# Chunked causal linear attention and ternary gated feed-forward with layer norms

A Trainium2 kernel in raw Bass, and a series of changes to it. Each change is traced through the code, then its result is given.

The kernel runs causal linear attention over 32 chunks of 128 tokens, then a gated feed-forward layer with ternary weights over 8 blocks of 512 tokens, with a residual and a layer norm after each. The sync engine issues the DMAs, the tensor engine does matmuls and transposes, the scalar and vector engines evacuate PSUM and split operands into high and low parts, and the gpsimd engine computes small statistics. Each engine runs its own program, mostly hardware loops with some iterations written out before or after them. PSUM holds four `state` and four `work` tensors of one bank each; `state` carries the running key-value sums in attention and the down projection in the feed-forward part, whose `res`, `silu_u`, `h32` and `hT` buffers reuse the `phase_a` space. Dependencies between engines are counting semaphores, most with a threshold computed from the chunk, block or tile index.

## The inputs

The reference program's inputs, by name, type and shape:

~~~text
L0_attn_x: float32 [1, 4096, 512]
L0_attn_Wq: float32 [512, 512]
L0_attn_Wk: float32 [512, 512]
L0_attn_Wv: float32 [512, 512]
L0_attn_Wg: float32 [512, 512]
L0_attn_Wp: float32 [512, 512]
L0_ffn_W_up: float32 [2048, 512]
L0_ffn_W_gate: float32 [2048, 512]
L0_ffn_W_down: float32 [512, 2048]
~~~

## The kernel

This version passes the check below.

~~~python
from contextlib import ExitStack
import numpy as np
import concourse.bass as bass
import concourse.mybir as mybir
from concourse.alu_op_type import AluOpType as ALU
ACT = mybir.ActivationFunctionType
AX = mybir.AxisListType
F32 = mybir.dt.float32
F32R = mybir.dt.float32r
F16 = mybir.dt.float16
I32 = mybir.dt.int32
P = 128
TOKENS, D, E = 4096, 512, 2048
KT = D // P
ET = E // P
CHUNKS = TOKENS // P
UNROLL = 4
BLOCK = 512
BLOCKS = TOKENS // BLOCK
TT = BLOCK // P
PIECE = 1024
MATS = 3
PIECES = MATS * D * E // (P * PIECE)
PER_MAT = PIECES // MATS
PER_STEP = PIECES // UNROLL
ROW_SCALE = 64.0
W_SCALE = 256.0
H_SCALE = 8.0
RMS_EPS = float(np.finfo(np.float32).eps)
LN_EPS = 1e-5
QUANT_EPS = 1e-8
EXPONENT_BITS = 0x7F800000
K_, Q_, G_, V_, OUT_ = range(5)
def at(i, p):
    i = i + p // UNROLL
    p = p % UNROLL
    return i * UNROLL + p, i * 2 + p // 2, i, p
def build(nc, x, w_attn, w_ffn, out):
    ctx = ExitStack()
    phase_a = ExitStack()
    def sem(name):
        return ctx.enter_context(nc.semaphore(name))
    def sb(name, shape, dt, where=ctx):
        return where.enter_context(nc.sbuf_tensor(name, shape, dt))
    y_dram = nc.dram_tensor("y_dram", (CHUNKS, P, D), F32, kind="Internal").ap()
    yh_dram = nc.dram_tensor("yh_dram", (CHUNKS, P, D), F16, kind="Internal").ap()
    yl_dram = nc.dram_tensor("yl_dram", (CHUNKS, P, D), F16, kind="Internal").ap()
    codes = sb("codes", [P, MATS * ET, D], F16)
    yT = [sb(f"yT{b}", [P, 2, KT, BLOCK], F16) for b in range(2)]
    ffn_scale = sb("ffn_scale", [P, 16], F32)
    asum = sb("asum", [P, PIECES], F32)
    thr = sb("thr", [P, PIECES], F32)
    nthr = sb("nthr", [P, PIECES], F32)
    minus_half = sb("minus_half", [P, PER_MAT], F32)
    ln = sb("ln", [P, 2, 2], F32)
    stats = sb("stats", [P, 6], F32)
    rstd = sb("rstd", [P, 2], F32)
    ln2 = sb("ln2", [P, TT, 2], F32)
    stats2 = sb("stats2", [P, TT, 6], F32)
    rstd2 = sb("rstd2", [P, TT], F32)
    w_proj = sb("w_proj", [P, 4, 2, KT, D], F16, phase_a)
    w_out = [sb(f"w_out_{n}", [P, KT, D], F32R, phase_a) for n in ("hi", "lo")]
    stage = sb("stage", [P, 4, PIECE], F32, phase_a)
    below = sb("below", [P, PIECE], F16, phase_a)
    kv = [sb(f"kv_{n}", [P, KT, D], F32R, phase_a) for n in ("hi", "lo")]
    x32 = sb("x32", [P, UNROLL, D], F32, phase_a)
    xn = sb("xn", [P, 2, D], F16, phase_a)
    xnT = sb("xnT", [P, 2, 2, KT, P], F16, phase_a)
    q32 = sb("q32", [P, D], F32, phase_a)
    k32 = sb("k32", [P, D], F32, phase_a)
    v32 = sb("v32", [P, D], F32, phase_a)
    qT = [sb(f"qT_{n}", [P, KT, P], F32R, phase_a) for n in ("hi", "lo")]
    kT = [sb(f"kT_{n}", [P, KT, P], F32R, phase_a) for n in ("hi", "lo")]
    kN = [sb(f"kN_{n}", [P, D], F32R, phase_a) for n in ("hi", "lo")]
    vN = [sb(f"vN_{n}", [P, D], F32R, phase_a) for n in ("hi", "lo")]
    sT32 = sb("sT32", [P, P], F32, phase_a)
    sT = [sb(f"sT_{n}", [P, P], F32R, phase_a) for n in ("hi", "lo")]
    gate_t = sb("gate_t", [P, D], F32, phase_a)
    og32 = sb("og32", [P, D], F32, phase_a)
    ogT = [sb(f"ogT_{n}", [P, KT, P], F32R, phase_a) for n in ("hi", "lo")]
    u32 = sb("u32", [P, D], F32, phase_a)
    y32 = sb("y32", [P, D], F32, phase_a)
    yhl = sb("yhl", [P, 2, D], F16, phase_a)
    squares = sb("squares", [P, D], F16, phase_a)
    junk = sb("junk", [P, PIECE], F16, phase_a)
    causal = sb("causal", [P, P], F32, phase_a)
    ident = sb("ident", [P, P], F32, phase_a)
    wmax = sb("wmax", [P, 4], F32, phase_a)
    wmax_all = sb("wmax_all", [P, 4], F32, phase_a)
    wpow = sb("wpow", [P, 4], F32, phase_a)
    winv = sb("winv", [P, 4], F32, phase_a)
    wscale = sb("wscale", [P, 4], F32, phase_a)
    wunscale = sb("wunscale", [P, 4], F32, phase_a)
    msum = sb("msum", [P, 4], F32, phase_a)
    msum_all = sb("msum_all", [P, 4], F32, phase_a)
    ssq = sb("ssq", [P, 2], F32, phase_a)
    rms = sb("rms", [P, 2], F32, phase_a)
    phase_a.close()
    def raw_weight(n):
        return codes[:, 8 * n:8 * n + 8, :].bitcast(F32).rearrange("p a b -> p (a b)")
    res = [sb(f"res{b}", [P, TT, D], F32) for b in range(2)]
    silu_u = sb("silu_u", [P, 2, BLOCK], F32)
    h32 = sb("h32", [P, BLOCK], F32)
    hT = [sb(f"hT_{n}", [P, 2, BLOCK], F16) for n in ("hi", "lo")]
    state = [ctx.enter_context(nc.psum_tensor(f"state{t}", [P, D], F32)) for t in range(4)]
    work = [ctx.enter_context(nc.psum_tensor(f"work{t}", [P, D], F32)) for t in range(4)]
    USES = 10
    TQ, TK, PK, SC, PQ, OO, TOG, PG, WP, PV = range(USES)
    def bank(p, use):
        return work[(USES * p + use) % 4]
    def bank_of(p, end):
        return (lambda use: state[{TQ: 0, TK: 1, SC: 2, OO: 3, TOG: 0, WP: 1}[use]]) if end else (lambda use: bank(p, use))
    consts_ready = sem("consts_ready")
    passed = sem("passed")
    fill_done = sem("fill_done")
    w_loaded = [sem(f"w_loaded{n}") for n in range(5)]
    wmax_ready, wmax_all_ready = sem("wmax_ready"), sem("wmax_all_ready")
    small = sem("small")
    whi_ready, wlo_ready, w_out_ready = sem("whi_ready"), sem("wlo_ready"), sem("w_out_ready")
    piece_loaded = [sem(f"piece_loaded{s}") for s in range(4)]
    abs_done, msum_ready, msum_all_ready, thr_ready = (sem(n) for n in ("abs_done", "msum_ready", "msum_all_ready", "thr_ready"))
    below_ready, piece_coded = sem("below_ready"), sem("piece_coded")
    x_loaded = [sem(f"x_loaded{s}") for s in range(UNROLL)]
    ssq_ready, ms_ready, rms_ready = sem("ssq_ready"), sem("ms_ready"), sem("rms_ready")
    xhi_ready, xlo_ready = sem("xhi_ready"), sem("xlo_ready")
    xT_loaded = [sem(f"xT_loaded{s}") for s in range(2)]
    pk_done, pq_done, pg_done, pv_done = (sem(n) for n in ("pk_done", "pq_done", "pg_done", "pv_done"))
    k_ready, q_ready, g_ready, v_ready = (sem(n) for n in ("k_ready", "q_ready", "g_ready", "v_ready"))
    tq_done, tk_done, tog_done = (sem(n) for n in ("tq_done", "tk_done", "tog_done"))
    qThi_ready, qTlo_ready = sem("qThi_ready"), sem("qTlo_ready")
    kThi_ready, kTlo_ready = sem("kThi_ready"), sem("kTlo_ready")
    ogThi_ready, ogTlo_ready = sem("ogThi_ready"), sem("ogTlo_ready")
    kNhi_ready, kNlo_ready = sem("kNhi_ready"), sem("kNlo_ready")
    vNhi_ready, vNlo_ready = sem("vNhi_ready"), sem("vNlo_ready")
    s_done, s_masked, shi_ready, slo_ready = (sem(n) for n in ("s_done", "s_masked", "shi_ready", "slo_ready"))
    o_done, og_ready = sem("o_done"), sem("og_ready")
    state_done, kvhi_ready, kvlo_ready = sem("state_done"), sem("kvhi_ready"), sem("kvlo_ready")
    wp_done, u_ready = sem("wp_done"), sem("u_ready")
    stats_ready, mv_ready, vareps_ready, rstd_ready = (sem(n) for n in ("stats_ready", "mv_ready", "vareps_ready", "rstd_ready"))
    y_ready, yhi_ready, ylo_ready = sem("y_ready"), sem("yhi_ready"), sem("ylo_ready")
    y_stored = sem("y_stored")
    yT_loaded = [sem(f"yT_loaded{b}") for b in range(2)]
    res_loaded = [sem(f"res_loaded{b}") for b in range(2)]
    up_done, gate_done, down_done = sem("up_done"), sem("gate_done"), sem("down_done")
    silu_ready, h_ready, hhi_ready, hlo_ready = (sem(n) for n in ("silu_ready", "h_ready", "hhi_ready", "hlo_ready"))
    z_read, stats2_ready, mv2_ready, vareps2_ready, rstd2_ready = (
        sem(n) for n in ("z_read", "stats2_ready", "mv2_ready", "vareps2_ready", "rstd2_ready"))
    out_ready = sem("out_ready")
    out_stored = [sem(f"out_stored{b}") for b in range(2)]
    block = ctx.enter_context(nc.Block())
    def carry(engine):
        engine.sem_inc(passed, 1)
    @block.sync
    def _(sp):
        def load_weight(n):
            sp.dma_start(raw_weight(n), w_attn[n]).then_inc(w_loaded[n], 16)
        def load_x(i, p):
            c, _, _, slot = at(i, p)
            sp.dma_start(x32[:, slot, :], x[c]).then_inc(x_loaded[slot], 16)
        def load_piece(t, slot):
            sp.dma_start(stage[:, slot, :], w_ffn[t]).then_inc(piece_loaded[slot], 16)
        def transpose_x(i, p):
            c, _, _, slot = at(i, p)
            sp.wait_ge(xhi_ready, c + 1)
            carry(sp)
            sp.dma_start(xnT[:, slot % 2, 0], xn[:, 0, :], transpose=True).then_inc(xT_loaded[slot % 2], 16)
            sp.wait_ge(xlo_ready, c + 1)
            carry(sp)
            sp.dma_start(xnT[:, slot % 2, 1], xn[:, 1, :], transpose=True).then_inc(xT_loaded[slot % 2], 16)
        def store_y(i, p):
            c, _, _, _ = at(i, p)
            sp.wait_ge(y_ready, c + 1)
            carry(sp)
            sp.dma_start(y_dram[c], y32[:]).then_inc(y_stored, 16)
            sp.wait_ge(yhi_ready, c + 1)
            carry(sp)
            sp.dma_start(yh_dram[c], yhl[:, 0, :]).then_inc(y_stored, 16)
            sp.wait_ge(ylo_ready, c + 1)
            carry(sp)
            sp.dma_start(yl_dram[c], yhl[:, 1, :]).then_inc(y_stored, 16)
        def load_transposed(b, slot):
            for part, src in enumerate((yh_dram, yl_dram)):
                sp.dma_start(yT[slot][:, part], src[bass.ts(b, TT)].rearrange("t p d -> (t p) d"),
                             transpose=True).then_inc(yT_loaded[slot], 16)
        def load_rows(b, slot):
            sp.dma_start(res[slot][:], y_dram[bass.ts(b, TT)].rearrange("t p d -> p t d")).then_inc(res_loaded[slot], 16)
        def store_block(b, slot):
            sp.wait_ge(out_ready, TT * (b + 1))
            carry(sp)
            sp.dma_start(out[bass.ts(b, TT)].rearrange("t p d -> p t d"), res[slot][:]).then_inc(out_stored[slot], 16)
        def step(i, p, first=False, summing=False, coding=False, last=False):
            c, _, _, _ = at(i, p)
            if summing:
                for t in range(PER_STEP * p, PER_STEP * (p + 1)):
                    if t >= 4:
                        sp.wait_ge(abs_done, t - 3)
                    load_piece(t, t % 4)
            if coding:
                if p == 0:
                    sp.wait_ge(abs_done, PIECES)
                sp.wait_ge(piece_coded, c - UNROLL + 1)
                carry(sp)
                load_piece(c - UNROLL, p)
            if last and p == 1:
                sp.wait_ge(y_stored, 48 * (CHUNKS - UNROLL))
                load_transposed(0, 0)
                load_transposed(1, 1)
            if not first:
                store_y(i, p - 1)
            if not (last and p >= 2):
                sp.wait_ge(pv_done, c + 1)
                carry(sp)
                transpose_x(i, p + 2)
            if not last:
                sp.wait_ge(u_ready, c + 1)
                carry(sp)
                load_x(i, p + UNROLL)
        load_x(0, 0)
        load_weight(K_)
        load_weight(Q_)
        load_x(0, 1)
        transpose_x(0, 0)
        load_weight(G_)
        load_weight(V_)
        load_weight(OUT_)
        load_x(0, 2)
        load_x(0, 3)
        transpose_x(0, 1)
        for p in range(UNROLL):
            step(0, p, first=p == 0, summing=True)
        with sp.Fori(1, CHUNKS // UNROLL - 1) as i:
            for p in range(UNROLL):
                step(i, p, coding=True)
        for p in range(UNROLL):
            step(CHUNKS // UNROLL - 1, p, last=True)
        store_y(CHUNKS // UNROLL - 1, UNROLL - 1)
        sp.wait_ge(y_stored, 48 * CHUNKS)
        load_rows(0, 0)
        load_rows(1, 1)
        with sp.Fori(0, BLOCKS // 2 - 1) as i:
            for s in range(2):
                b = i * 2 + s
                store_block(b, s)
                load_transposed(b + 2, s)
                sp.wait_ge(out_stored[s], 16 * (i + 1))
                carry(sp)
                load_rows(b + 2, s)
        store_block(BLOCKS - 2, 0)
        for tt in range(TT):
            sp.wait_ge(out_ready, TT * (BLOCKS - 1) + tt + 1)
            sp.dma_start(out[TT * (BLOCKS - 1) + tt], res[1][:, tt, :]).then_inc(out_stored[1], 16)
        sp.wait_ge(out_stored[0], 16 * (BLOCKS // 2))
        sp.wait_ge(out_stored[1], 16 * (BLOCKS // 2 - 1 + TT))
    @block.tensor
    def _(pe):
        PARTS = ((0, 0), (0, 1), (1, 0))
        def project(i, p, which, use, done):
            _, _, _, slot = at(i, p)
            dst = bank(p - 1, use)
            for k in range(KT):
                for n, (a, b) in enumerate(PARTS):
                    mm = pe.matmul(dst[:], xnT[:, slot % 2, a, k, :], w_proj[:, which, b, k, :],
                                   start=n == 0 and k == 0, stop=n == 2 and k == KT - 1)
            mm.then_inc(done, 1)
        def transposes(dst, src, done):
            for k in range(KT):
                mm = pe.transpose(dst[:, k * P:(k + 1) * P], src[:, k * P:(k + 1) * P], ident[:])
            mm.then_inc(done, 1)
        def split_product(dst, lhs, rhs, start, stop):
            for n, (a, b) in enumerate(PARTS):
                mm = pe.matmul(dst, lhs[a], rhs[b], start=start and n == 0, stop=stop and n == 2, skip_group_check=True)
            return mm
        def tiles(t, n):
            return [t[0][:, n, :], t[1][:, n, :]]
        def step(i, p, first=False, last=False):
            c, _, _, _ = at(i, p)
            end = last and p == UNROLL - 1
            my = bank_of(p, end)
            if end:
                pe.wait_ge(kvlo_ready, KT * c)
            elif first:
                pe.wait_ge(k_ready, 1)
            else:
                pe.wait_ge(ogTlo_ready, c)
            pe.wait_ge(q_ready, c + 1)
            transposes(my(TQ), q32, tq_done)
            pe.wait_ge(k_ready, c + 1)
            if not end:
                pe.wait_ge(g_ready, c + 1)
            transposes(my(TK), k32, tk_done)
            if not first:
                pe.wait_ge(u_ready, c)
            if end:
                pe.wait_ge(yT_loaded[0], 32)
                expand(0, 0, 0, UP)
            else:
                _, c2, _, slot = at(i, p + 1)
                pe.wait_ge(xT_loaded[slot % 2], 32 * (c2 + 1))
                project(i, p + 1, K_, PK, pk_done)
            pe.wait_ge(qTlo_ready, c + 1)
            pe.wait_ge(kTlo_ready, c + 1)
            if not end:
                pe.wait_ge(v_ready, c + 1)
            for k in range(KT):
                mm = split_product(my(SC)[:, 0:P], tiles(kT, k), tiles(qT, k), k == 0, k == KT - 1)
            mm.then_inc(s_done, 1)
            if end:
                pe.wait_ge(ogTlo_ready, c)
                pe.wait_ge(piece_coded, UNROLL + PIECES)
                expand(0, 0, 0, GATE)
            else:
                project(i, p + 1, Q_, PQ, pq_done)
            pe.wait_ge(slo_ready, c + 1)
            pe.wait_ge(vNlo_ready, c + 1)
            mm = split_product(my(OO)[:], [sT[0][:], sT[1][:]], [vN[0][:], vN[1][:]], True, first)
            if not first:
                pe.wait_ge(kvlo_ready, KT * c)
                for k in range(KT):
                    mm = split_product(my(OO)[:], tiles(qT, k), tiles(kv, k), False, k == KT - 1)
            mm.then_inc(o_done, 1)
            if end:
                pe.wait_ge(v_ready, c + 1)
                expand(0, 0, 1, UP)
            else:
                pe.wait_ge(kNlo_ready, c + 1)
                for t in range(KT):
                    split_product(state[t][:], [part[:, t * P:(t + 1) * P] for part in kN], [vN[0][:], vN[1][:]],
                                  first, True).then_inc(state_done, 1)
                pe.wait_ge(k_ready, c + 2)
            pe.wait_ge(og_ready, c + 1)
            transposes(my(TOG), og32, tog_done)
            if end:
                pe.wait_ge(g_ready, c + 1)
                expand(0, 0, 1, GATE)
            else:
                project(i, p + 1, G_, PG, pg_done)
                pe.wait_ge(q_ready, c + 2)
            pe.wait_ge(ogTlo_ready, c + 1)
            if first:
                pe.wait_ge(w_out_ready, 1)
            for k in range(KT):
                mm = split_product(my(WP)[:], tiles(ogT, k), tiles(w_out, k), k == 0, k == KT - 1)
            mm.then_inc(wp_done, 1)
            if not end:
                project(i, p + 1, V_, PV, pv_done)
        UP, GATE = 0, 1
        def expand(b, slot, t, which):
            dst, done = (work[t % 2], up_done) if which == UP else (work[2 + t % 2], gate_done)
            for k in range(KT):
                for part in range(2):
                    mm = pe.matmul(dst[:], codes[:, which * ET + t, k * P:(k + 1) * P], yT[slot][:, part, k, :],
                                   start=part == 0 and k == 0, stop=part == 1 and k == KT - 1)
            mm.then_inc(done, 1)
        pe.wait_ge(consts_ready, 3)
        pe.wait_ge(xT_loaded[0], 32)
        for n, (which, use, done) in enumerate(((K_, PK, pk_done), (Q_, PQ, pq_done), (G_, PG, pg_done), (V_, PV, pv_done))):
            pe.wait_ge(wlo_ready, n + 1)
            project(0, 0, which, use, done)
        for p in range(UNROLL):
            step(0, p, first=p == 0)
        with pe.Fori(1, CHUNKS // UNROLL - 1) as i:
            for p in range(UNROLL):
                step(i, p)
        for p in range(UNROLL):
            step(CHUNKS // UNROLL - 1, p, last=True)
        def contract(b, t):
            if t == 0:
                pe.wait_ge(z_read, TT * (b + 1))
            pe.wait_ge(hlo_ready, b * ET + t + 1)
            for part in range(2):
                for tt in range(TT):
                    mm = pe.matmul(state[tt][:], hT[part][:, t % 2, tt * P:(tt + 1) * P], codes[:, 2 * ET + t, :],
                                   start=t == 0 and part == 0, stop=t == ET - 1 and part == 1, skip_group_check=True)
            mm.then_inc(down_done, 1)
        def ffn_block(b, b2, slot, last=False):
            for t in range(ET):
                ahead = (t + 2) % ET
                if not (last and ahead < 2):
                    nb, nslot = (b, slot) if t < ET - 2 else (b + 1, 1 - slot)
                    if t == ET - 2:
                        pe.wait_ge(yT_loaded[1 - slot], 32 * (b2 + slot + 1))
                    pe.wait_ge(h_ready, nb * ET + ahead + 1)
                    expand(nb, nslot, ahead, UP)
                    expand(nb, nslot, ahead, GATE)
                contract(b, t)
        with pe.Fori(0, BLOCKS // 2 - 1) as i:
            for s in range(2):
                ffn_block(i * 2 + s, i, s)
        ffn_block(BLOCKS - 2, BLOCKS // 2 - 1, 0)
        ffn_block(BLOCKS - 1, BLOCKS // 2 - 1, 1, last=True)
    @block.scalar
    def _(act):
        def square_x(i, p):
            c, _, c4, slot = at(i, p)
            act.wait_ge(x_loaded[slot], 16 * (c4 + 1))
            act.wait_ge(ssq_ready, c)
            act.activation(squares[:], x32[:, slot, :], ACT.Square, accum_out=ssq[:, slot % 2:slot % 2 + 1]).then_inc(ssq_ready, 1)
        def norm_x(i, p):
            c, c2, _, slot = at(i, p)
            act.wait_ge(rms_ready, c + 1)
            if not (isinstance(c, int) and c == 0):
                pc, pc2, _, pslot = at(i, p - 1)
                act.wait_ge(xT_loaded[pslot % 2], 32 * (pc2 + 1))
            act.activation(xn[:, 0, :], x32[:, slot, :], ACT.Copy, scale=rms[:, slot % 2:slot % 2 + 1]).then_inc(xhi_ready, 1)
        def project_k(c, p):
            act.wait_ge(pk_done, c + 1)
            act.wait_ge(kNlo_ready, c)
            act.activation(k32[:], bank(p - 1, PK)[:], ACT.Silu, scale=wunscale[:, K_:K_ + 1]).then_inc(k_ready, 1)
        def project_q(c, p):
            act.wait_ge(pq_done, c + 1)
            act.activation(q32[:], bank(p - 1, PQ)[:], ACT.Silu, scale=wunscale[:, Q_:Q_ + 1]).then_inc(q_ready, 1)
        def project_g(c, p):
            act.wait_ge(pg_done, c + 1)
            act.wait_ge(og_ready, c)
            act.activation(gate_t[:], bank(p - 1, PG)[:], ACT.Tanh, scale=wunscale[:, G_:G_ + 1]).then_inc(g_ready, 1)
        def project_v(c, p):
            act.wait_ge(pv_done, c + 1)
            act.wait_ge(vNlo_ready, c)
            act.activation(v32[:], bank(p - 1, PV)[:], ACT.Silu, scale=wunscale[:, V_:V_ + 1]).then_inc(v_ready, 1)
        def sum_pieces(p, third):
            n = PER_STEP // 3
            for t in range(PER_STEP * p + n * third, PER_STEP * p + n * (third + 1)):
                act.wait_ge(piece_loaded[t % 4], 16 * (t // 4 + 1))
                act.wait_ge(abs_done, t)
                act.activation(junk[:], stage[:, t % 4, :], ACT.Abs, accum_out=asum[:, t:t + 1]).then_inc(abs_done, 1)
        def step(i, p, summing=False, last=False):
            c, _, _, _ = at(i, p)
            nxt = not (last and p == UNROLL - 1)
            my = bank_of(p, not nxt)
            act.wait_ge(tq_done, c + 1)
            act.activation(qT[0][:], my(TQ)[:].rearrange("p (k t) -> p k t", k=KT), ACT.Copy).then_inc(qThi_ready, 1)
            act.wait_ge(tk_done, c + 1)
            act.activation(kT[0][:], my(TK)[:].rearrange("p (k t) -> p k t", k=KT), ACT.Copy).then_inc(kThi_ready, 1)
            if not (last and p >= 2):
                square_x(i, p + 2)
            if summing:
                sum_pieces(p, 0)
            if nxt:
                project_k(c + 1, p + 1)
            if not (last and p >= 2):
                norm_x(i, p + 2)
            if nxt:
                project_q(c + 1, p + 1)
            if summing:
                sum_pieces(p, 1)
            act.wait_ge(tog_done, c + 1)
            act.activation(ogT[0][:], my(TOG)[:].rearrange("p (k t) -> p k t", k=KT), ACT.Copy).then_inc(ogThi_ready, 1)
            if nxt:
                for t in range(KT):
                    act.wait_ge(state_done, KT * c + t + 1)
                    act.activation(kv[0][:, t, :], state[t][:], ACT.Copy).then_inc(kvhi_ready, 1)
                project_g(c + 1, p + 1)
                if summing:
                    sum_pieces(p, 2)
                project_v(c + 1, p + 1)
        def split_weight(n):
            src = raw_weight(n)
            act.wait_ge(w_loaded[n], 16)
            if n < OUT_:
                act.wait_ge(small, 5 * (n + 1))
                act.activation(w_proj[:, n, 0].rearrange("p k d -> p (k d)"), src, ACT.Copy,
                               scale=wscale[:, n:n + 1]).then_inc(whi_ready, 1)
            else:
                act.activation(w_out[0][:].rearrange("p k d -> p (k d)"), src, ACT.Copy).then_inc(whi_ready, 1)
        square_x(0, 0)
        norm_x(0, 0)
        square_x(0, 1)
        split_weight(K_)
        split_weight(Q_)
        norm_x(0, 1)
        project_k(0, 0)
        split_weight(G_)
        project_q(0, 0)
        split_weight(V_)
        project_g(0, 0)
        split_weight(OUT_)
        project_v(0, 0)
        for p in range(UNROLL):
            step(0, p, summing=True)
        with act.Fori(1, CHUNKS // UNROLL - 1) as i:
            for p in range(UNROLL):
                step(i, p)
        for p in range(UNROLL):
            step(CHUNKS // UNROLL - 1, p, last=True)
        act.wait_ge(small, 30)
        def tile(b, t):
            n = b * ET + t
            act.wait_ge(up_done, n + 1)
            act.wait_ge(h_ready, n + 1)
            act.activation(silu_u[:, t % 2, :], work[t % 2][:], ACT.Silu, scale=ffn_scale[:, 0:1]).then_inc(silu_ready, 1)
            act.wait_ge(h_ready, n + 3)
            if not (isinstance(n, int) and n < 2):
                act.wait_ge(down_done, n - 1)
            act.activation(hT[0][:, t % 2, :], h32[:], ACT.Copy).then_inc(hhi_ready, 1)
        for t in range(ET):
            tile(0, t)
        with act.Fori(1, BLOCKS) as b:
            for t in range(ET):
                tile(b, t)
    @block.vector
    def _(dve):
        def small_done(n):
            dve.wait_ge(small, n)
        def largest_weight(n):
            dve.wait_ge(w_loaded[n], 16)
            dve.tensor_reduce(wmax[:, n:n + 1], raw_weight(n), AX.X, ALU.max, apply_absolute_value=True).then_inc(wmax_ready, 1)
        def scale_of_weight(n):
            col = slice(n, n + 1)
            dve.wait_ge(wmax_all_ready, n + 1)
            dve.tensor_scalar(wmax_all[:, col], wmax_all[:, col], 2.0 ** -100, None, ALU.max).then_inc(small, 1)
            small_done(5 * n + 1)
            dve.tensor_scalar(wpow[:, col].bitcast(I32), wmax_all[:, col].bitcast(I32), EXPONENT_BITS, None,
                              ALU.bitwise_and).then_inc(small, 1)
            small_done(5 * n + 2)
            dve.reciprocal(winv[:, col], wpow[:, col]).then_inc(small, 1)
            small_done(5 * n + 3)
            dve.tensor_scalar(wscale[:, col], winv[:, col], W_SCALE, None, ALU.mult).then_inc(small, 1)
            dve.tensor_scalar(wunscale[:, col], wpow[:, col], (0.5 if n == G_ else 1.0) / (W_SCALE * ROW_SCALE), None,
                              ALU.mult).then_inc(small, 1)
        def split_weight(n):
            dve.wait_ge(whi_ready, n + 1)
            dve.scalar_tensor_tensor(out=w_proj[:, n, 1].rearrange("p k d -> p (k d)"), in0=raw_weight(n),
                                     scalar=wscale[:, n:n + 1], in1=w_proj[:, n, 0].rearrange("p k d -> p (k d)"),
                                     op0=ALU.mult, op1=ALU.subtract).then_inc(wlo_ready, 1)
        def norm_x(i, p):
            c, _, _, slot = at(i, p)
            dve.wait_ge(xhi_ready, c + 1)
            dve.scalar_tensor_tensor(out=xn[:, 1, :], in0=x32[:, slot, :], scalar=rms[:, slot % 2:slot % 2 + 1],
                                     in1=xn[:, 0, :], op0=ALU.mult, op1=ALU.subtract).then_inc(xlo_ready, 1)
        def split_k(c):
            dve.wait_ge(k_ready, c + 1)
            dve.tensor_copy(kN[0][:], k32[:]).then_inc(kNhi_ready, 1)
            dve.wait_ge(kNhi_ready, c + 1)
            dve.tensor_tensor(kN[1][:], k32[:], kN[0][:].bitcast(F32), ALU.subtract).then_inc(kNlo_ready, 1)
        def split_v(c):
            dve.wait_ge(v_ready, c + 1)
            dve.tensor_copy(vN[0][:], v32[:]).then_inc(vNhi_ready, 1)
            dve.wait_ge(vNhi_ready, c + 1)
            dve.tensor_tensor(vN[1][:], v32[:], vN[0][:].bitcast(F32), ALU.subtract).then_inc(vNlo_ready, 1)
        def low_of(dst, src, hi, hi_ready, value, done):
            dve.wait_ge(hi_ready, value)
            dve.tensor_tensor(dst, src, hi.bitcast(F32), ALU.subtract).then_inc(done, 1)
        def store_norm(i, p):
            c, _, _, _ = at(i, p)
            dve.wait_ge(rstd_ready, c + 1)
            dve.wait_ge(y_stored, 48 * c)
            dve.tensor_scalar(y32[:], u32[:], ln[:, 0, 0:1], rstd[:, 0:1], ALU.subtract, ALU.mult).then_inc(y_ready, 1)
            dve.wait_ge(y_ready, c + 1)
            dve.tensor_scalar(yhl[:, 0, :], y32[:], ROW_SCALE, None, ALU.mult).then_inc(yhi_ready, 1)
            dve.wait_ge(yhi_ready, c + 1)
            dve.scalar_tensor_tensor(out=yhl[:, 1, :], in0=y32[:], scalar=ROW_SCALE, in1=yhl[:, 0, :],
                                     op0=ALU.mult, op1=ALU.subtract).then_inc(ylo_ready, 1)
        def step(i, p, first=False, coding=False, last=False):
            c, _, _, _ = at(i, p)
            nxt = not (last and p == UNROLL - 1)
            my = bank_of(p, not nxt)
            low_of(qT[1][:], my(TQ)[:].rearrange("p (k t) -> p k t", k=KT), qT[0][:], qThi_ready, c + 1, qTlo_ready)
            low_of(kT[1][:], my(TK)[:].rearrange("p (k t) -> p k t", k=KT), kT[0][:], kThi_ready, c + 1, kTlo_ready)
            dve.wait_ge(s_done, c + 1)
            dve.tensor_tensor(sT32[:], my(SC)[:, 0:P], causal[:], ALU.mult).then_inc(s_masked, 1)
            dve.wait_ge(s_masked, c + 1)
            dve.tensor_copy(sT[0][:], sT32[:]).then_inc(shi_ready, 1)
            dve.wait_ge(shi_ready, c + 1)
            dve.tensor_tensor(sT[1][:], sT32[:], sT[0][:].bitcast(F32), ALU.subtract).then_inc(slo_ready, 1)
            if not first:
                store_norm(i, p - 1)
            if coding:
                dve.wait_ge(piece_loaded[p], 16 * (PER_STEP + i))
                if p == 0:
                    dve.wait_ge(thr_ready, 1)
                dve.wait_ge(piece_coded, c)
                piece = c - UNROLL
                dve.tensor_scalar(below[:], stage[:, p, :], nthr[:, bass.ts(piece, 1)], None, ALU.is_lt).then_inc(below_ready, 1)
                dve.wait_ge(below_ready, piece + 1)
                dve.scalar_tensor_tensor(out=codes[:, bass.ts(piece, 2), :].rearrange("p a b -> p (a b)"),
                                         in0=stage[:, p, :], scalar=thr[:, bass.ts(piece, 1)], in1=below[:],
                                         op0=ALU.is_gt, op1=ALU.subtract).then_inc(piece_coded, 1)
            if not (last and p >= 2):
                norm_x(i, p + 2)
            dve.wait_ge(o_done, c + 1)
            dve.scalar_tensor_tensor(out=og32[:], in0=gate_t[:], scalar=1.0, in1=my(OO)[:],
                                     op0=ALU.add, op1=ALU.mult).then_inc(og_ready, 1)
            low_of(ogT[1][:], my(TOG)[:].rearrange("p (k t) -> p k t", k=KT), ogT[0][:], ogThi_ready, c + 1, ogTlo_ready)
            if nxt:
                for t in range(KT):
                    low_of(kv[1][:, t, :], state[t][:], kv[0][:, t, :], kvhi_ready, KT * c + t + 1, kvlo_ready)
                split_k(c + 1)
            dve.wait_ge(wp_done, c + 1)
            dve.scalar_tensor_tensor(out=u32[:], in0=my(WP)[:], scalar=0.5, in1=x32[:, p % UNROLL, :],
                                     op0=ALU.mult, op1=ALU.add).then_inc(u_ready, 1)
            dve.wait_ge(u_ready, c + 1)
            dve.bn_stats(stats[:], u32[:]).then_inc(stats_ready, 1)
            dve.wait_ge(stats_ready, c + 1)
            carry(dve)
            dve.bn_aggr(ln[:, 0, :], stats[:]).then_inc(mv_ready, 1)
            if nxt:
                split_v(c + 1)
        def thresholds():
            dve.wait_ge(abs_done, PIECES)
            dve.tensor_reduce(msum[:, 0:MATS], asum[:].rearrange("p (m j) -> p m j", m=MATS), AX.X, ALU.add).then_inc(msum_ready, 1)
            dve.wait_ge(msum_all_ready, 1)
            dve.tensor_scalar(ffn_scale[:, 0:MATS], msum_all[:, 0:MATS], 1.0 / (D * E), QUANT_EPS, ALU.mult, ALU.add).then_inc(small, 1)
            small_done(21)
            for m in range(MATS):
                dve.tensor_scalar(nthr[:, m * PER_MAT:(m + 1) * PER_MAT], minus_half[:], ffn_scale[:, m:m + 1], None,
                                  ALU.mult).then_inc(small, 1)
            small_done(24)
            dve.tensor_scalar(thr[:], nthr[:], -1.0, None, ALU.mult).then_inc(thr_ready, 1)
            dve.reciprocal(ffn_scale[:, 5:6], ffn_scale[:, 0:1]).then_inc(small, 1)
            dve.tensor_tensor(ffn_scale[:, 6:7], ffn_scale[:, 0:1], ffn_scale[:, 1:2], ALU.mult).then_inc(small, 1)
            small_done(26)
            dve.tensor_scalar(ffn_scale[:, 3:4], ffn_scale[:, 5:6], 1.0 / (H_SCALE * ROW_SCALE), None, ALU.mult).then_inc(small, 1)
            dve.tensor_tensor(ffn_scale[:, 7:8], ffn_scale[:, 6:7], ffn_scale[:, 2:3], ALU.mult).then_inc(small, 1)
            small_done(28)
            dve.tensor_scalar(ffn_scale[:, 4:5], ffn_scale[:, 7:8], H_SCALE, None, ALU.mult).then_inc(small, 1)
            dve.tensor_scalar(ffn_scale[:, 0:1], ffn_scale[:, 0:1], 1.0 / ROW_SCALE, None, ALU.mult).then_inc(small, 1)
        dve.sem_inc(z_read, TT)
        dve.sem_inc(h_ready, 2)
        dve.sem_inc(piece_coded, UNROLL)
        dve.memset(minus_half[:], -0.5).then_inc(consts_ready, 1)
        largest_weight(K_)
        norm_x(0, 0)
        scale_of_weight(K_)
        largest_weight(Q_)
        split_weight(K_)
        scale_of_weight(Q_)
        largest_weight(G_)
        split_weight(Q_)
        norm_x(0, 1)
        scale_of_weight(G_)
        largest_weight(V_)
        split_weight(G_)
        scale_of_weight(V_)
        split_k(0)
        split_weight(V_)
        split_v(0)
        dve.wait_ge(consts_ready, 3)
        for p in range(UNROLL):
            step(0, p, first=p == 0)
        thresholds()
        with dve.Fori(1, CHUNKS // UNROLL - 1) as i:
            for p in range(UNROLL):
                step(i, p, coding=True)
        for p in range(UNROLL):
            step(CHUNKS // UNROLL - 1, p, last=True)
        def tile(b, t):
            n = b * ET + t
            dve.wait_ge(silu_ready, n + 1)
            dve.wait_ge(gate_done, n + 1)
            dve.wait_ge(hlo_ready, n)
            dve.scalar_tensor_tensor(out=h32[:], in0=silu_u[:, t % 2, :], scalar=ffn_scale[:, 3:4], in1=work[2 + t % 2][:],
                                     op0=ALU.mult, op1=ALU.mult).then_inc(h_ready, 1)
            dve.wait_ge(hhi_ready, n + 1)
            dve.tensor_tensor(hT[1][:, t % 2, :], h32[:], hT[0][:, t % 2, :], ALU.subtract).then_inc(hlo_ready, 1)
        def residual(b, b2, slot):
            dve.wait_ge(res_loaded[slot], 16 * (b2 + 1))
            dve.wait_ge(down_done, ET * (b + 1))
            for tt in range(TT):
                dve.scalar_tensor_tensor(out=res[slot][:, tt, :], in0=state[tt][:], scalar=ffn_scale[:, 4:5],
                                         in1=res[slot][:, tt, :], op0=ALU.mult, op1=ALU.add).then_inc(z_read, 1)
        def norm_stats(b, slot):
            for tt in range(TT):
                dve.wait_ge(z_read, TT * (b + 1) + tt + 1)
                dve.bn_stats(stats2[:, tt, :], res[slot][:, tt, :]).then_inc(stats2_ready, 1)
            for tt in range(TT):
                dve.wait_ge(stats2_ready, TT * b + tt + 1)
                carry(dve)
                bn = dve.bn_aggr(ln2[:, tt, :], stats2[:, tt, :])
            bn.then_inc(mv2_ready, 1)
        def norm_out(b, slot):
            dve.wait_ge(rstd2_ready, b + 1)
            for tt in range(TT):
                dve.tensor_scalar(res[slot][:, tt, :], res[slot][:, tt, :], ln2[:, tt, 0:1], rstd2[:, tt:tt + 1],
                                  ALU.subtract, ALU.mult).then_inc(out_ready, 1)
        def ffn_block(b, b2, slot, first=False):
            for t in range(ET):
                tile(b, t)
                if first and t == 1:
                    store_norm(CHUNKS // UNROLL - 1, UNROLL - 1)
                if not first:
                    if t == 1:
                        residual(b - 1, b2 - (1 - slot), 1 - slot)
                    if t == 2:
                        norm_stats(b - 1, 1 - slot)
                    if t == 4:
                        norm_out(b - 1, 1 - slot)
        ffn_block(0, 0, 0, first=True)
        ffn_block(1, 0, 1)
        with dve.Fori(1, BLOCKS // 2) as i:
            for s in range(2):
                ffn_block(i * 2 + s, i, s)
        residual(BLOCKS - 1, BLOCKS // 2 - 1, 1)
        norm_stats(BLOCKS - 1, 1)
        norm_out(BLOCKS - 1, 1)
    @block.gpsimd
    def _(pool):
        pool.memset(causal[:], 1.0).then_inc(fill_done, 1)
        pool.memset(ident[:], 0.0).then_inc(fill_done, 1)
        pool.wait_ge(fill_done, 2)
        pool.affine_select(out=causal[:], in_=causal[:], compare_op=ALU.is_ge, fill=0.0, base=0, pattern=[[1, P]],
                           channel_multiplier=-1).then_inc(consts_ready, 1)
        pool.affine_select(out=ident[:], in_=ident[:], compare_op=ALU.not_equal, fill=1.0, base=0, pattern=[[1, P]],
                           channel_multiplier=-1).then_inc(consts_ready, 1)
        pool.wait_ge(consts_ready, 3)
        def rms_of(i, p):
            c, _, _, slot = at(i, p)
            col = slice(slot % 2, slot % 2 + 1)
            pool.wait_ge(ssq_ready, c + 1)
            carry(pool)
            s2 = ROW_SCALE * ROW_SCALE
            pool.tensor_scalar(ssq[:, col], ssq[:, col], 1.0 / (D * s2), RMS_EPS / s2, ALU.mult, ALU.add).then_inc(ms_ready, 1)
            pool.wait_ge(ms_ready, c + 1)
            pool.tensor_tensor(rms[:, col], ssq[:, col], minus_half[:, 0:1], ALU.pow).then_inc(rms_ready, 1)
        def weight_max(n):
            pool.wait_ge(wmax_ready, n + 1)
            pool.partition_all_reduce(wmax_all[:, n:n + 1], wmax[:, n:n + 1], P, bass.bass_isa.ReduceOp.max).then_inc(wmax_all_ready, 1)
        def rstd_of(c):
            pool.wait_ge(mv_ready, c + 1)
            carry(pool)
            pool.tensor_scalar(ln[:, 0, 1:2], ln[:, 0, 1:2], LN_EPS, None, ALU.add).then_inc(vareps_ready, 1)
            pool.wait_ge(vareps_ready, c + 1)
            pool.tensor_tensor(rstd[:, 0:1], ln[:, 0, 1:2], minus_half[:, 0:1], ALU.pow).then_inc(rstd_ready, 1)
        def step(i, p, last=False):
            c, _, _, _ = at(i, p)
            if not (last and p >= 2):
                rms_of(i, p + 2)
            rstd_of(c)
        rms_of(0, 0)
        weight_max(K_)
        rms_of(0, 1)
        weight_max(Q_)
        weight_max(G_)
        weight_max(V_)
        pool.wait_ge(whi_ready, OUT_ + 1)
        pool.tensor_tensor(w_out[1][:].rearrange("p k d -> p (k d)"), raw_weight(OUT_),
                           w_out[0][:].bitcast(F32).rearrange("p k d -> p (k d)"), ALU.subtract).then_inc(w_out_ready, 1)
        for p in range(UNROLL):
            step(0, p)
        pool.wait_ge(msum_ready, 1)
        pool.partition_all_reduce(msum_all[:, 0:MATS], msum[:, 0:MATS], P, bass.bass_isa.ReduceOp.add).then_inc(msum_all_ready, 1)
        with pool.Fori(1, CHUNKS // UNROLL - 1) as i:
            for p in range(UNROLL):
                step(i, p)
        for p in range(UNROLL):
            step(CHUNKS // UNROLL - 1, p, last=True)
        with pool.Fori(0, BLOCKS) as b:
            pool.wait_ge(mv2_ready, b + 1)
            carry(pool)
            pool.tensor_scalar(ln2[:, :, 1:2], ln2[:, :, 1:2], LN_EPS, None, ALU.add).then_inc(vareps2_ready, 1)
            pool.wait_ge(vareps2_ready, b + 1)
            pool.tensor_tensor(rstd2[:], ln2[:, :, 1], minus_half[:, 0:TT], ALU.pow).then_inc(rstd2_ready, 1)
    ctx.close()
def kernel(**inputs):
    import concourse.bacc as bacc
    from concourse.bass_utils import run_bass_kernel_spmd
    f = {n: np.asarray(a) for n, a in inputs.items()}
    def contraction_first(w):
        o, i = w.shape
        return w.T.reshape(i // P, P, o).transpose(1, 0, 2)
    w_attn = np.stack([contraction_first(f[f"L0_attn_W{n}"]).reshape(P, KT * D) for n in "kqgvp"])
    mats = [contraction_first(f[f"L0_ffn_W_{n}"]).reshape(P, KT, ET, P).transpose(0, 2, 1, 3).reshape(P, PER_MAT, PIECE)
            for n in ("up", "gate")] + [contraction_first(f["L0_ffn_W_down"]).reshape(P, PER_MAT, PIECE)]
    w_ffn = np.concatenate([m.transpose(1, 0, 2) for m in mats])
    arrays = {
        "x": np.ascontiguousarray(f["L0_attn_x"].reshape(CHUNKS, P, D)),
        "w_attn": np.ascontiguousarray(w_attn),
        "w_ffn": np.ascontiguousarray(w_ffn),
    }
    nc = bacc.Bacc("TRN2", target_bir_lowering=False, num_devices=1)
    args = [nc.dram_tensor(n, a.shape, mybir.dt.from_np(a.dtype), kind="ExternalInput").ap() for n, a in arrays.items()]
    out = nc.dram_tensor("out", (CHUNKS, P, D), F32, kind="ExternalOutput").ap()
    build(nc, *args, out)
    r = run_bass_kernel_spmd(nc, [arrays], core_ids=[0])
    return r.results[0]["out"].reshape(1, TOKENS, D)
~~~

## The check

Each version is built for the chip and then run in the instruction-level simulator with its race detector on. The run must end, and the outputs must be finite and agree with the reference within bounds. A version can fail by a data race (a PSUM bank conflict among them), a semaphore race, a deadlock, NaN or inf, wrong values, a read of memory that it has not written, or a refusal by the build. The simulator fills memory that was never written with NaN and refuses most reads of bytes that still belong to an earlier tile.

## Change 1, to the kernel above

~~~diff
--- before.py
+++ after.py
@@ -654,24 +654,26 @@
             dve.tensor_tensor(hT[1][:, t % 2, :], h32[:], hT[0][:, t % 2, :], ALU.subtract).then_inc(hlo_ready, 1)
         def residual(b, b2, slot):
             dve.wait_ge(res_loaded[slot], 16 * (b2 + 1))
-            dve.wait_ge(down_done, ET * (b + 1))
             for tt in range(TT):
+                dve.wait_ge(down_done, TT * (ET * b + ET - 1) + tt + 1)
                 dve.scalar_tensor_tensor(out=res[slot][:, tt, :], in0=state[tt][:], scalar=ffn_scale[:, 4:5],
                                          in1=res[slot][:, tt, :], op0=ALU.mult, op1=ALU.add).then_inc(z_read, 1)
-        def norm_stats(b, slot):
-            for tt in range(TT):
+        def norm_stats(b, slot, tts):
+            for tt in tts:
                 dve.wait_ge(z_read, TT * (b + 1) + tt + 1)
                 dve.bn_stats(stats2[:, tt, :], res[slot][:, tt, :]).then_inc(stats2_ready, 1)
+        def norm_moments(b):
             for tt in range(TT):
                 dve.wait_ge(stats2_ready, TT * b + tt + 1)
                 carry(dve)
                 bn = dve.bn_aggr(ln2[:, tt, :], stats2[:, tt, :])
             bn.then_inc(mv2_ready, 1)
-        def norm_out(b, slot):
+        def norm_out(b, slot, tts):
             dve.wait_ge(rstd2_ready, b + 1)
-            for tt in range(TT):
+            for tt in tts:
                 dve.tensor_scalar(res[slot][:, tt, :], res[slot][:, tt, :], ln2[:, tt, 0:1], rstd2[:, tt:tt + 1],
                                   ALU.subtract, ALU.mult).then_inc(out_ready, 1)
+        HALVES = (range(TT // 2), range(TT // 2, TT))
         def ffn_block(b, b2, slot, first=False):
             for t in range(ET):
                 tile(b, t)
@@ -680,18 +682,21 @@
                 if not first:
                     if t == 1:
                         residual(b - 1, b2 - (1 - slot), 1 - slot)
-                    if t == 2:
-                        norm_stats(b - 1, 1 - slot)
+                    if t in (2, 3):
+                        norm_stats(b - 1, 1 - slot, HALVES[t - 2])
                     if t == 4:
-                        norm_out(b - 1, 1 - slot)
+                        norm_moments(b - 1)
+                    if t in (6, 7):
+                        norm_out(b - 1, 1 - slot, HALVES[t - 6])
         ffn_block(0, 0, 0, first=True)
         ffn_block(1, 0, 1)
         with dve.Fori(1, BLOCKS // 2) as i:
             for s in range(2):
                 ffn_block(i * 2 + s, i, s)
         residual(BLOCKS - 1, BLOCKS // 2 - 1, 1)
-        norm_stats(BLOCKS - 1, 1)
-        norm_out(BLOCKS - 1, 1)
+        norm_stats(BLOCKS - 1, 1, range(TT))
+        norm_moments(BLOCKS - 1)
+        norm_out(BLOCKS - 1, 1, range(TT))
     @block.gpsimd
     def _(pool):
         pool.memset(causal[:], 1.0).then_inc(fill_done, 1)
~~~

The change makes `residual` wait on `down_done` once per `tt`, with a threshold scaled by `TT`, and spreads `norm_stats`, `norm_moments` and `norm_out` over later tiles. Two things are to be checked: whether the increments that `contract` gives `down_done` reach each count `residual` waits for, and whether `mv2_ready`, `rstd2_ready` and `out_ready` still follow the work they announce.

`contract` carries its increment outside both loops, `mm.then_inc(down_done, 1)`, and the diff leaves that line alone, so `down_done` rises by 1 per call. Block 0 makes ET = 16 calls and brings it to 16. The first `residual` runs in vector block 1 at `t == 1` with b = 0, and for `tt` = 0 it waits for 4 * (16 * 0 + 15) + 1 = 61.

The seventeenth increment belongs to `contract(1, 0)`, which first waits for `z_read` to reach TT * 2 = 8. `z_read` holds only the 4 from `dve.sem_inc(z_read, TT)`, and the only other additions come from `residual`. The vector engine waits for a matmul that waits for the instruction it is holding.

The later stages are in order among themselves: `norm_moments` waits on `stats2_ready` for each `tt`, its last `bn_aggr` raises `mv2_ready`, and both halves of `norm_out` wait for `rstd2_ready` before the four `out_ready` increments. All of them stand behind the blocked `residual`, so `out_ready` stays at 0 and `store_block(0, 0)` waits as well.

Verdict: it deadlocks.

Result: the version deadlocked.

~~~text
DeadlockException: Deadlock detected!
simulate(): machine quiescent with 9 timeline(s) still parked — deadlock:
  Core 0: DVE waits for PE, PE waits for DVE.
  The program has branches, so an instruction said to be still to come may never run.
  Core 0: DVE is stuck at I-5537 (TensorScalarPtr, kernel.py:659): down_done (Sem181) is 16 and must be >= 61. PE I-2163 (Matmult, kernel.py:372) adds 1 on each pass of its loop, and PE is stuck in that loop at I-2617; 63 more instructions would add to it.
  Core 0: PE is stuck at I-2617 (EventSemaphore, just before kernel.py:372): z_read (Sem186) is 4 and must be >= 8. DVE I-5537 (TensorScalarPtr, kernel.py:659) would add 1, but DVE is stuck at it; 15 more instructions would add to it.
[cut]
~~~

## Change 2, to the kernel above

~~~diff
--- before.py
+++ after.py
@@ -367,11 +367,11 @@
             if t == 0:
                 pe.wait_ge(z_read, TT * (b + 1))
             pe.wait_ge(hlo_ready, b * ET + t + 1)
-            for part in range(2):
-                for tt in range(TT):
+            for tt in range(TT):
+                for part in range(2):
                     mm = pe.matmul(state[tt][:], hT[part][:, t % 2, tt * P:(tt + 1) * P], codes[:, 2 * ET + t, :],
                                    start=t == 0 and part == 0, stop=t == ET - 1 and part == 1, skip_group_check=True)
-            mm.then_inc(down_done, 1)
+                mm.then_inc(down_done, 1)
         def ffn_block(b, b2, slot, last=False):
             for t in range(ET):
                 ahead = (t + 2) % ET
@@ -490,7 +490,7 @@
             act.activation(silu_u[:, t % 2, :], work[t % 2][:], ACT.Silu, scale=ffn_scale[:, 0:1]).then_inc(silu_ready, 1)
             act.wait_ge(h_ready, n + 3)
             if not (isinstance(n, int) and n < 2):
-                act.wait_ge(down_done, n - 1)
+                act.wait_ge(down_done, TT * (n - 1))
             act.activation(hT[0][:, t % 2, :], h32[:], ACT.Copy).then_inc(hhi_ready, 1)
         for t in range(ET):
             tile(0, t)
@@ -654,8 +654,8 @@
             dve.tensor_tensor(hT[1][:, t % 2, :], h32[:], hT[0][:, t % 2, :], ALU.subtract).then_inc(hlo_ready, 1)
         def residual(b, b2, slot):
             dve.wait_ge(res_loaded[slot], 16 * (b2 + 1))
-            dve.wait_ge(down_done, ET * (b + 1))
             for tt in range(TT):
+                dve.wait_ge(down_done, TT * (ET * b + ET - 1) + tt + 1)
                 dve.scalar_tensor_tensor(out=res[slot][:, tt, :], in0=state[tt][:], scalar=ffn_scale[:, 4:5],
                                          in1=res[slot][:, tt, :], op0=ALU.mult, op1=ALU.add).then_inc(z_read, 1)
         def norm_stats(b, slot):
~~~

The change makes `contract` finish one `state[tt]` at a time and increment `down_done` after each, and rescales the waits in the scalar `tile` and in `residual`. Two things are to be checked: whether `TT * (n - 1)` covers the last read of the `hT` slot about to be rewritten, and whether `residual`'s count for each `tt` implies the final matmul into `state[tt]`.

For tile n the scalar `tile` rewrites `hT[0][:, t % 2, :]`, a slot last read by the `contract` of tile n - 2. The increment now stands inside the `tt` loop, on the `part` 1 matmul, so a call adds 4, and calls 0 to n - 2 add 4(n - 1). The Trainium skill's page "TensorE: Matmul & The Clock Gate" states that MATMULs start and complete in program order, so `TT * (n - 1)` means that all eight matmuls of that call have ended. The `hT[1]` write follows through `hhi_ready`. The awaited call needs `hlo_ready` of only n - 1, which earlier tiles supply.

Before `contract(b, 15)` there are 16b + 15 calls, worth 4(16b + 15) increments. Its own `tt` iteration supplies increment tt + 1 after those, on the matmul with `stop` set. For b = 0, `state[0]` is released at 61 and `state[3]` at 64. The tensor engine may still write `state[1]` while `state[0]` is read, but each `state` tensor fills its own 2 KiB bank. `contract(b + 1, 0)` still waits for all four `z_read` increments.

Verdict: it passes the check.

Result: the version passed the check.

## Change 3, on top of change 2

~~~diff
--- before.py
+++ after.py
@@ -364,10 +364,10 @@
         for p in range(UNROLL):
             step(CHUNKS // UNROLL - 1, p, last=True)
         def contract(b, t):
-            if t == 0:
-                pe.wait_ge(z_read, TT * (b + 1))
             pe.wait_ge(hlo_ready, b * ET + t + 1)
             for tt in range(TT):
+                if t == 0:
+                    pe.wait_ge(z_read, TT * b + tt + 1)
                 for part in range(2):
                     mm = pe.matmul(state[tt][:], hT[part][:, t % 2, tt * P:(tt + 1) * P], codes[:, 2 * ET + t, :],
                                    start=t == 0 and part == 0, stop=t == ET - 1 and part == 1, skip_group_check=True)
@@ -658,20 +658,22 @@
                 dve.wait_ge(down_done, TT * (ET * b + ET - 1) + tt + 1)
                 dve.scalar_tensor_tensor(out=res[slot][:, tt, :], in0=state[tt][:], scalar=ffn_scale[:, 4:5],
                                          in1=res[slot][:, tt, :], op0=ALU.mult, op1=ALU.add).then_inc(z_read, 1)
-        def norm_stats(b, slot):
-            for tt in range(TT):
+        def norm_stats(b, slot, tts):
+            for tt in tts:
                 dve.wait_ge(z_read, TT * (b + 1) + tt + 1)
                 dve.bn_stats(stats2[:, tt, :], res[slot][:, tt, :]).then_inc(stats2_ready, 1)
+        def norm_moments(b):
             for tt in range(TT):
                 dve.wait_ge(stats2_ready, TT * b + tt + 1)
                 carry(dve)
                 bn = dve.bn_aggr(ln2[:, tt, :], stats2[:, tt, :])
             bn.then_inc(mv2_ready, 1)
-        def norm_out(b, slot):
+        def norm_out(b, slot, tts):
             dve.wait_ge(rstd2_ready, b + 1)
-            for tt in range(TT):
+            for tt in tts:
                 dve.tensor_scalar(res[slot][:, tt, :], res[slot][:, tt, :], ln2[:, tt, 0:1], rstd2[:, tt:tt + 1],
                                   ALU.subtract, ALU.mult).then_inc(out_ready, 1)
+        HALVES = (range(TT // 2), range(TT // 2, TT))
         def ffn_block(b, b2, slot, first=False):
             for t in range(ET):
                 tile(b, t)
@@ -680,18 +682,21 @@
                 if not first:
                     if t == 1:
                         residual(b - 1, b2 - (1 - slot), 1 - slot)
-                    if t == 2:
-                        norm_stats(b - 1, 1 - slot)
+                    if t in (2, 3):
+                        norm_stats(b - 1, 1 - slot, HALVES[t - 2])
                     if t == 4:
-                        norm_out(b - 1, 1 - slot)
+                        norm_moments(b - 1)
+                    if t in (6, 7):
+                        norm_out(b - 1, 1 - slot, HALVES[t - 6])
         ffn_block(0, 0, 0, first=True)
         ffn_block(1, 0, 1)
         with dve.Fori(1, BLOCKS // 2) as i:
             for s in range(2):
                 ffn_block(i * 2 + s, i, s)
         residual(BLOCKS - 1, BLOCKS // 2 - 1, 1)
-        norm_stats(BLOCKS - 1, 1)
-        norm_out(BLOCKS - 1, 1)
+        norm_stats(BLOCKS - 1, 1, range(TT))
+        norm_moments(BLOCKS - 1)
+        norm_out(BLOCKS - 1, 1, range(TT))
     @block.gpsimd
     def _(pool):
         pool.memset(causal[:], 1.0).then_inc(fill_done, 1)
~~~

The change has `contract` wait on `z_read` separately for each `state[tt]` and spreads `norm_stats`, `norm_moments` and `norm_out` over tiles 2 to 7. Two things are to be checked: whether `TT * b + tt + 1` implies that `residual` has read `state[tt]` before `contract` restarts it, and whether `stats2`, `ln2` and `rstd2` are complete when each later stage reads them.

`z_read` starts at 4 from `dve.sem_inc(z_read, TT)`, and `residual` adds 1 after each `state[tt]` it reads. Before block b - 1's `residual` the count is 4 + 4(b - 1) = 4b, so `TT * b + tt + 1` is reached exactly when that call has read `state[tt]`. In block 0 the thresholds are 1 to 4 and are met at once. While `state[tt + 1]` is being read, the restart of `state[tt]` uses another bank. The `hlo_ready` wait now comes first and needs `tile(b, 0)`, which the vector engine runs before that `residual` at `t == 1`, so no circle arises.

`norm_stats` writes `stats2` rows 0 and 1 at tile 2 and rows 2 and 3 at tile 3, each raising `stats2_ready`. `norm_moments` at tile 4 waits for each row's count, and its last `bn_aggr` raises `mv2_ready`. The gpsimd engine then adds `LN_EPS` in `ln2`, writes `rstd2` and raises `rstd2_ready`, which both `norm_out` halves await at tiles 6 and 7. The next writes to `stats2`, `ln2` and `rstd2` all follow tile 7, in the following block or after the loop.

Verdict: it passes the check.

Result: the version passed the check.

## Change 4, on top of change 3

~~~diff
--- before.py
+++ after.py
@@ -69,10 +69,13 @@
     q32 = sb("q32", [P, D], F32, phase_a)
     k32 = sb("k32", [P, D], F32, phase_a)
     v32 = sb("v32", [P, D], F32, phase_a)
-    qT = [sb(f"qT_{n}", [P, KT, P], F32R, phase_a) for n in ("hi", "lo")]
+    qT_parts = sb("qT_parts", [P, KT, 2, P], F32R, phase_a)
+    qT = [qT_parts[:, :, part, :] for part in range(2)]
     kT = [sb(f"kT_{n}", [P, KT, P], F32R, phase_a) for n in ("hi", "lo")]
     kN = [sb(f"kN_{n}", [P, D], F32R, phase_a) for n in ("hi", "lo")]
     vN = [sb(f"vN_{n}", [P, D], F32R, phase_a) for n in ("hi", "lo")]
+    s_cross = sb("s_cross", [P, P], F32, phase_a)
+    s_sum = sb("s_sum", [P, P], F32, phase_a)
     sT32 = sb("sT32", [P, P], F32, phase_a)
     sT = [sb(f"sT_{n}", [P, P], F32R, phase_a) for n in ("hi", "lo")]
     gate_t = sb("gate_t", [P, D], F32, phase_a)
@@ -132,7 +135,8 @@
     ogThi_ready, ogTlo_ready = sem("ogThi_ready"), sem("ogTlo_ready")
     kNhi_ready, kNlo_ready = sem("kNhi_ready"), sem("kNlo_ready")
     vNhi_ready, vNlo_ready = sem("vNhi_ready"), sem("vNlo_ready")
-    s_done, s_masked, shi_ready, slo_ready = (sem(n) for n in ("s_done", "s_masked", "shi_ready", "slo_ready"))
+    s_done, s_crossed, s_summed, s_masked, shi_ready, slo_ready = (
+        sem(n) for n in ("s_done", "s_crossed", "s_summed", "s_masked", "shi_ready", "slo_ready"))
     o_done, og_ready = sem("o_done"), sem("og_ready")
     state_done, kvhi_ready, kvlo_ready = sem("state_done"), sem("kvhi_ready"), sem("kvlo_ready")
     wp_done, u_ready = sem("wp_done"), sem("u_ready")
@@ -302,7 +306,10 @@
             if not end:
                 pe.wait_ge(v_ready, c + 1)
             for k in range(KT):
-                mm = split_product(my(SC)[:, 0:P], tiles(kT, k), tiles(qT, k), k == 0, k == KT - 1)
+                pe.matmul(my(SC)[:, 0:2 * P], kT[0][:, k, :], qT_parts[:, k].rearrange("p a t -> p (a t)"),
+                          start=k == 0, stop=k == KT - 1, skip_group_check=True)
+                mm = pe.matmul(my(SC)[:, 0:P], kT[1][:, k, :], qT[0][:, k, :], start=False, stop=k == KT - 1,
+                               skip_group_check=True)
             mm.then_inc(s_done, 1)
             if end:
                 pe.wait_ge(ogTlo_ready, c)
@@ -383,6 +390,7 @@
                     expand(nb, nslot, ahead, UP)
                     expand(nb, nslot, ahead, GATE)
                 contract(b, t)
+        pe.wait_ge(u_ready, CHUNKS)
         with pe.Fori(0, BLOCKS // 2 - 1) as i:
             for s in range(2):
                 ffn_block(i * 2 + s, i, s)
@@ -428,7 +436,7 @@
             nxt = not (last and p == UNROLL - 1)
             my = bank_of(p, not nxt)
             act.wait_ge(tq_done, c + 1)
-            act.activation(qT[0][:], my(TQ)[:].rearrange("p (k t) -> p k t", k=KT), ACT.Copy).then_inc(qThi_ready, 1)
+            act.activation(qT[0], my(TQ)[:].rearrange("p (k t) -> p k t", k=KT), ACT.Copy).then_inc(qThi_ready, 1)
             act.wait_ge(tk_done, c + 1)
             act.activation(kT[0][:], my(TK)[:].rearrange("p (k t) -> p k t", k=KT), ACT.Copy).then_inc(kThi_ready, 1)
             if not (last and p >= 2):
@@ -550,14 +558,27 @@
             dve.wait_ge(yhi_ready, c + 1)
             dve.scalar_tensor_tensor(out=yhl[:, 1, :], in0=y32[:], scalar=ROW_SCALE, in1=yhl[:, 0, :],
                                      op0=ALU.mult, op1=ALU.subtract).then_inc(ylo_ready, 1)
+        def tile(b, t):
+            n = b * ET + t
+            dve.wait_ge(silu_ready, n + 1)
+            dve.wait_ge(gate_done, n + 1)
+            dve.wait_ge(hlo_ready, n)
+            dve.scalar_tensor_tensor(out=h32[:], in0=silu_u[:, t % 2, :], scalar=ffn_scale[:, 3:4], in1=work[2 + t % 2][:],
+                                     op0=ALU.mult, op1=ALU.mult).then_inc(h_ready, 1)
+            dve.wait_ge(hhi_ready, n + 1)
+            dve.tensor_tensor(hT[1][:, t % 2, :], h32[:], hT[0][:, t % 2, :], ALU.subtract).then_inc(hlo_ready, 1)
         def step(i, p, first=False, coding=False, last=False):
             c, _, _, _ = at(i, p)
             nxt = not (last and p == UNROLL - 1)
             my = bank_of(p, not nxt)
-            low_of(qT[1][:], my(TQ)[:].rearrange("p (k t) -> p k t", k=KT), qT[0][:], qThi_ready, c + 1, qTlo_ready)
+            low_of(qT[1], my(TQ)[:].rearrange("p (k t) -> p k t", k=KT), qT[0], qThi_ready, c + 1, qTlo_ready)
             low_of(kT[1][:], my(TK)[:].rearrange("p (k t) -> p k t", k=KT), kT[0][:], kThi_ready, c + 1, kTlo_ready)
             dve.wait_ge(s_done, c + 1)
-            dve.tensor_tensor(sT32[:], my(SC)[:, 0:P], causal[:], ALU.mult).then_inc(s_masked, 1)
+            dve.tensor_copy(s_cross[:], my(SC)[:, P:2 * P]).then_inc(s_crossed, 1)
+            dve.wait_ge(s_crossed, c + 1)
+            dve.tensor_tensor(s_sum[:], my(SC)[:, 0:P], s_cross[:], ALU.add).then_inc(s_summed, 1)
+            dve.wait_ge(s_summed, c + 1)
+            dve.tensor_tensor(sT32[:], s_sum[:], causal[:], ALU.mult).then_inc(s_masked, 1)
             dve.wait_ge(s_masked, c + 1)
             dve.tensor_copy(sT[0][:], sT32[:]).then_inc(shi_ready, 1)
             dve.wait_ge(shi_ready, c + 1)
@@ -585,6 +606,8 @@
                 for t in range(KT):
                     low_of(kv[1][:, t, :], state[t][:], kv[0][:, t, :], kvhi_ready, KT * c + t + 1, kvlo_ready)
                 split_k(c + 1)
+            if not nxt:
+                tile(0, 0)
             dve.wait_ge(wp_done, c + 1)
             dve.scalar_tensor_tensor(out=u32[:], in0=my(WP)[:], scalar=0.5, in1=x32[:, p % UNROLL, :],
                                      op0=ALU.mult, op1=ALU.add).then_inc(u_ready, 1)
@@ -643,15 +666,6 @@
                 step(i, p, coding=True)
         for p in range(UNROLL):
             step(CHUNKS // UNROLL - 1, p, last=True)
-        def tile(b, t):
-            n = b * ET + t
-            dve.wait_ge(silu_ready, n + 1)
-            dve.wait_ge(gate_done, n + 1)
-            dve.wait_ge(hlo_ready, n)
-            dve.scalar_tensor_tensor(out=h32[:], in0=silu_u[:, t % 2, :], scalar=ffn_scale[:, 3:4], in1=work[2 + t % 2][:],
-                                     op0=ALU.mult, op1=ALU.mult).then_inc(h_ready, 1)
-            dve.wait_ge(hhi_ready, n + 1)
-            dve.tensor_tensor(hT[1][:, t % 2, :], h32[:], hT[0][:, t % 2, :], ALU.subtract).then_inc(hlo_ready, 1)
         def residual(b, b2, slot):
             dve.wait_ge(res_loaded[slot], 16 * (b2 + 1))
             for tt in range(TT):
@@ -676,7 +690,8 @@
         HALVES = (range(TT // 2), range(TT // 2, TT))
         def ffn_block(b, b2, slot, first=False):
             for t in range(ET):
-                tile(b, t)
+                if not (first and t == 0):
+                    tile(b, t)
                 if first and t == 1:
                     store_norm(CHUNKS // UNROLL - 1, UNROLL - 1)
                 if not first:
~~~

The change packs `qT` into `qT_parts`, forms scores in two column ranges added on the vector engine, and moves `tile(0, 0)` ahead of the last `u32`, with a `u_ready` wait before the FFN loop. Two things are to be checked: whether `my(SC)` accumulates exactly the three partial products, and whether `contract` leaves `state[1]` alone until `u32` is read from it, with no circular wait.

For each `k` the first matmul multiplies `kT[0]` by 256 columns of `qT_parts`: columns 0 to 127 take high times high, columns 128 to 255 take high k times low q. The second adds `kT[1]` times `qT[0]` to columns 0 to 127. Only the wide matmul at k = 0 has `start`; by the Trainium skill's PSUM page it clears the bank's written bits and sets them on its own columns, so the other seven accumulate. After `s_done`, `s_cross` takes the upper columns and `s_sum` adds them with a single PSUM input, giving the three products once each.

In the last step `my(WP)` is `state[1]`, and `tile(0, 0)` now precedes its read into `u32`, so `hlo_ready` of 1 no longer covers that read. `pe.wait_ge(u_ready, CHUNKS)` stands before every `contract`, and the count reaches 32 only when that read completes. `tile(0, 0)` needs the first UP and GATE expansions, and `wp_done` needs `ogTlo_ready`, raised before `tile(0, 0)`. The tensor engine issues all of that before its new wait, so no wait is circular. The buffers that `tile(0, 0)` now fills earlier lie in reused space: `res`, `silu_u`, `h32` and `hT` are allocated in that order over the space that `w_proj` began, 26,624 bytes per partition against its 32,768, and `project` last reads `w_proj` before the first UP expansion.

Verdict: it passes the check.

Result: the version passed the check.
